# A change to a kernel

A Trainium2 kernel in raw Bass. Each change is traced through the code before it is run; then its result is given, and at the end why.

## The inputs

The reference program's inputs, by name, type and shape:

~~~text
L0_attn_x: float32 [2, 1024, 256]
L0_attn_W_in: float32 [1344, 256]
L0_attn_conv_w: float32 [768, 4]
L0_attn_dt_bias: float32 [64]
L0_attn_A_log: float32 [64]
L0_attn_D: float32 [64]
L0_attn_norm_w: float32 [512]
L0_attn_W_out: float32 [256, 512]
L0_ffn_w_gate: float32 [256, 8]
L0_ffn_w_gate_up: float32 [8, 256, 256]
L0_ffn_w_down: float32 [8, 128, 256]
L0_ffn_w_sh_gate_up: float32 [256, 1024]
L0_ffn_w_sh_down: float32 [512, 256]
L1_attn_w_qkv: float32 [768, 256]
L1_attn_b_qkv: float32 [768]
L1_attn_w_out: float32 [256, 256]
L1_attn_b_out: float32 [256]
L1_ffn_w1: float32 [1024, 256]
L1_ffn_b1: float32 [1024]
L1_ffn_w2: float32 [256, 1024]
L1_ffn_b2: float32 [256]
L2_attn_ln_scale: float32 [256]
L2_attn_ln_bias: float32 [256]
L2_attn_mix_k: float32 [256]
L2_attn_mix_v: float32 [256]
L2_attn_mix_r: float32 [256]
L2_attn_time_first: float32 [256]
L2_attn_time_decay: float32 [256]
L2_attn_Wk: float32 [256, 256]
L2_attn_Wv: float32 [256, 256]
L2_attn_Wr: float32 [256, 256]
L2_attn_Wo: float32 [256, 256]
L2_ffn_wq_gate: int32 [704, 256]
L2_ffn_s_gate: float32 [704]
L2_ffn_wq_up: int32 [704, 256]
L2_ffn_s_up: float32 [704]
L2_ffn_wq_down: int32 [256, 704]
L2_ffn_s_down: float32 [256]
L3_attn_ln1_g: float32 [256]
L3_attn_ln1_b: float32 [256]
L3_attn_ln2_g: float32 [256]
L3_attn_ln2_b: float32 [256]
L3_attn_tm_g: float32 [256]
L3_attn_tm_b: float32 [256]
L3_attn_time_decay: float32 [256]
L3_attn_time_first: float32 [256]
L3_attn_Wk: float32 [256, 256]
L3_attn_Wv: float32 [256, 256]
L3_attn_Wr: float32 [256, 256]
L3_attn_Wo: float32 [256, 256]
L3_attn_bo: float32 [256]
L3_attn_cm_g: float32 [256]
L3_attn_cm_b: float32 [256]
L3_attn_Wck: float32 [256, 1024]
L3_attn_Wcv: float32 [1024, 256]
L3_attn_Wcr: float32 [256, 256]
L3_ffn_router_weight: float32 [8, 256]
L3_ffn_router_bias: float32 [8]
L3_ffn_gate_up_proj: float32 [8, 256, 512]
L3_ffn_gate_up_proj_bias: float32 [8, 512]
L3_ffn_down_proj: float32 [8, 256, 256]
L3_ffn_down_proj_bias: float32 [8, 256]
~~~

## The kernel

This version passes the check below. Parts that the changes do not touch are left out, as marked.

~~~python
from contextlib import ExitStack
import concourse.bass as bass
from concourse import mybir
from concourse.alu_op_type import AluOpType as ALU
F32 = mybir.dt.float32
I32 = mybir.dt.int32
ACT = mybir.ActivationFunctionType
AX = mybir.AxisListType
P = 128
BATCH, SEQ, DIM = 2, 1024, 256
TOKENS = BATCH * SEQ
TILES = TOKENS // P
GROUP = 512
GT = GROUP // P
HALVES = SEQ // GROUP
# ... lines 16 to 20 left out
N_EXP = 8
SHARED = 4
L0_UNITS = SHARED + N_EXP
COLS = [("conv_w", CONV_BLK * CONV_K), ("D", Z_BLK), ("norm_w", Z_BLK), ("b_qkv", 6), ("b1", 8),
# ... lines 25 to 37 left out
COL_AT, N_COLS = offsets(COLS)
ROW_AT, N_ROWS = offsets(ROWS)
L0_ROW_AT, N_L0_ROWS = offsets(L0_ROWS)
class Event:
    def __init__(self, sem, per, credit=0, base=0):
        self.sem, self.per, self.credit, self.base = sem, per, credit, base
    def grant(self, eng):
        eng.sem_inc(self.sem, self.credit)
    def done(self, trip, n=None):
        n = self.per - 1 if n is None else n
        return self.base + self.credit + trip * self.per + n + 1
    def room(self, trip, n=0):
        return self.base + trip * self.per + n + 1
# ... lines 51 to 56 left out
    def wait_filled(self, eng, trip, n):
        eng.wait_ge(self.filled.sem, self.filled.done(trip, n))
def spread(ap, axis, n):
    wide = ap.unsqueeze(axis)
    shape = list(wide.shape)
    shape[axis] = n
    return wide.broadcast_to(shape)
def layer0(nc, mem, ctx, io):
    sb, ps, sem = mem.scoped(ctx, "l0")
    RING = 4
    x, ident, ones = mem.x, mem.ident, mem.ones
    col, row = mem.col, mem.l0_row
    w = mem.l0
    before = sb("before", [P, 1, P])
    after = sb("after", [P, P])
# ... lines 72 to 80 left out
    hT = sb("hT", [P, L0_UNITS, GROUP])
    lg = sb("lg", [P, GT, N_EXP])
# ... lines 83 to 85 left out
    esum = sb("esum", [P, GT])
# ... lines 87 to 109 left out
    bank = [ps(f"l0_b{i}", [P, GROUP]) for i in range(8)]
# ... lines 111 to 171 left out
    def _(pe):
        def mm(out, lhsT, rhs, start=True, stop=True, **kw):
            return nc.tensor.matmul(out, lhsT, rhs, start=start, stop=stop, **kw)
        def down(g, n):
# ... lines 176 to 305 left out
    def _(act):
        act.wait_ge(mem.l0_row_ready, 16)
        nc.scalar.activation(exp_a[:, :], row("A_log"), ACT.Exp).then_inc(expa_ready.sem, 1)
        with act.Fori(0, BATCH) as b:
            with act.Fori(0, HALVES) as half:
# ... lines 311 to 329 left out
                def softplus():
# ... lines 331 to 336 left out
                    nc.scalar.activation(dta[:, :, :], dta[:, :, :], ACT.Ln, bias=1.0).then_inc(soft_ready.sem, 1)
# ... lines 338 to 382 left out
    def _(pool):
# ... lines 384 to 393 left out
        with pool.Fori(0, BATCH) as b:
            with pool.Fori(0, HALVES) as half:
# ... lines 396 to 401 left out
                for c in range(NCH):
                    for k in range(HB):
# ... lines 404 to 408 left out
                        nc.gpsimd.tensor_tensor(r[:, n % RING, :, :], spread(before[:, 0, :], 1, 4),
                                                spread(a[:, c, h0:h0 + 13:4], 2, P), ALU.mult).then_inc(
# ... lines 411 to 415 left out
    def _(dve):
# ... lines 417 to 460 left out
        with dve.Fori(0, BATCH) as b:
# ... lines 462 to 464 left out
            with dve.Fori(0, HALVES) as half:
# ... lines 466 to 519 left out
                for u in range(L0_UNITS):
# ... lines 521 to 524 left out
                    nc.vector.tensor_tensor(hT[:, u, :], sg[:, u % 2, :], bank[5][:, :], ALU.mult).then_inc(
# ... lines 526 to 535 left out
                def take_xs(c):
# ... lines 537 to 541 left out
                    nc.vector.tensor_tensor(wx[:, :].rearrange("p (h e) -> p h e", e=HEAD_P), xs3,
                                            spread(wdt[:, c, :], 2, HEAD_P), ALU.mult)
# ... lines 544 to 551 left out
                def finish_y(c):
                    tok = slice(c * P, (c + 1) * P)
                    dve.wait_ge(y_ready.sem, y_ready.done(g, c))
                    for k in range(Z_BLK):
                        nc.vector.scalar_tensor_tensor(out=yg[:, k, :], in0=xbc[:, k, tok], scalar=col("D", k),
# ... lines 557 to 564 left out
                for c in range(NCH):
                    for k in range(HB):
                        n = c * HB + k
                        dve.wait_ge(e_ready.sem, e_ready.done(g, n))
                        nc.vector.scalar_tensor_tensor(out=e[:, n % RING, :, :], in0=e[:, n % RING, :, :], scalar=1.0,
                                                       in1=spread(cbm[:, c % 2, :], 1, 4), op0=ALU.min,
                                                       op1=ALU.mult).then_inc(m_ready.sem, 1)
                        if k == 0:
                            misc_b.wait_filled(dve, g, off_job(c))
                            nc.vector.tensor_tensor(yoff[:, :].rearrange("p (h e) -> p h e", e=HEAD_P),
                                                    bank[7][:, :].rearrange("p (h e) -> p h e", e=HEAD_P),
                                                    spread(decay[:, 0, c, :], 2, HEAD_P), ALU.mult).then_inc(
# ... lines 577 to 581 left out
                            nc.vector.tensor_tensor(st3, st3, spread(decay[:, 2, c, :], 2, HEAD_P), ALU.mult)
# ... lines 583 to 603 left out
class Jobs:
# ... lines 605 to 619 left out
    def bank(self, job):
        return self.banks[:, self.place[job][0], :]
# ... lines 622 to 626 left out
    def wait_filled(self, eng, trip, job):
        b, n = self.place[job]
        eng.wait_ge(self.filled[b].sem, self.filled[b].done(trip, n))
    def free(self, last, job):
        last.then_inc(self.freed[self.place[job][0]].sem, 1)
HB_TILES = SEQ // P
FFN_BLK = 8
BIT_EPS = 1e-8
def layer1(nc, mem, ctx, io):
    sb, ps, sem = mem.scoped(ctx, "l1")
    x, ident, ones, col, row, w = mem.x, mem.ident, mem.ones, mem.col, mem.row, mem.l1
# ... lines 638 to 645 left out
    hT = sb("hT", [P, FFN_BLK, GROUP])
# ... lines 647 to 659 left out
    for hf in range(HALVES):
# ... lines 661 to 663 left out
        for n in names:
            order.append((n, at % 8))
# ... lines 666 to 677 left out
    jobs = Jobs(mem, banks, BATCH, order)
# ... lines 679 to 701 left out
    def _(pe):
# ... lines 703 to 708 left out
        with pe.Fori(0, BATCH) as b:
            for hf in range(HALVES):
# ... lines 711 to 741 left out
                for t in range(GT // 2):
                    jobs.wait_room(pe, b, ("d", hf, t))
                    for i in range(2):
                        for f in range(FFN_BLK):
                            last = mm(jobs.bank(("d", hf, t))[:, i * DIM:(i + 1) * DIM],
                                      hT[:, f, (2 * t + i) * P:(2 * t + i + 1) * P], w.w2[:, f, :],
# ... lines 748 to 790 left out
    def _(act):
        with act.Fori(0, BATCH) as b:
            for hf in range(HALVES):
# ... lines 794 to 796 left out
                jobs.free(act.drain(), ("xnT", hf, 1))
                for name, dst, base in (("k", kT, 2), ("q", qT, 0)):
                    for m in range(DK):
                        jobs.wait_filled(act, b, (name, hf, m))
                        nc.scalar.activation(dst[:, m, half], jobs.bank((name, hf, m)), ACT.Identity,
                                             bias=col("b_qkv", base + m)).then_inc(kq_ready.sem, 1)
                        jobs.free(act.drain(), (name, hf, m))
                for f in range(FFN_BLK):
                    jobs.wait_filled(act, b, ("f", hf, f))
                    nc.scalar.activation(hT[:, f, :], jobs.bank(("f", hf, f)), ACT.Gelu,
                                         bias=col("b1", f)).then_inc(h_ready.sem, 1)
                    jobs.free(act.drain(), ("f", hf, f))
            def turn(qt):
# ... lines 810 to 816 left out
                jobs.free(act.drain(), ("t", qt, 1))
            def context(hf):
                for k in range(DK):
                    jobs.wait_filled(act, b, ("c", hf, k))
                    nc.scalar.activation(cT[:, k, :], jobs.bank(("c", hf, k)), ACT.Copy).then_inc(c_ready.sem, 1)
                    jobs.free(act.drain(), ("c", hf, k))
            for qt in range(HB_TILES):
# ... lines 824 to 827 left out
                nc.scalar.activation(prob[:, qt % 2, :], banks[:, s0:s0 + 2, :].rearrange("p a k -> p (a k)"),
                                     ACT.Exp, bias=nmax[:, qt % 2, :], scale=1.0 / DIM ** 0.5,
                                     accum_out=prob_sum[:, qt:qt + 1])
                act.drain().then_inc(prob_ready.sem, 1)
                for i in range(2):
                    jobs.free(act.drain(), ("s", qt, i))
                if qt > 0:
                    turn(qt - 1)
                if qt % GT == 0 and qt > 0:
                    context(qt // GT - 1)
            turn(HB_TILES - 1)
            context(HALVES - 1)
    @block.gpsimd
    def _(pool):
        pool.wait_ge(mem.row_ready, 16)
        nc.gpsimd.tensor_tensor(bias_row[:, :], row("b_out"), row("b2"), ALU.add)
        pool.drain()
        with pool.Fori(0, BATCH) as b:
            for hf in range(HALVES):
# ... lines 847 to 851 left out
                nc.gpsimd.tensor_tensor(xg, xg, spread(bias_row[:, :], 1, GT), ALU.add).then_inc(bias_added.sem, 1)
    @block.vector
    def _(dve):
        jobs.grant(dve)
        dve.wait_ge(w.sem, 16 * 4)
        for i, part in enumerate((w.w1, w.w2)):
# ... lines 858 to 868 left out
        for i, part in enumerate((w.w1, w.w2)):
# ... lines 870 to 877 left out
        with dve.Fori(0, BATCH) as b:
            for hf in range(HALVES):
# ... lines 880 to 895 left out
                jobs.free(dve.drain(), ("xnT", hf, 0))
                for t in range(GT // 2):
                    jobs.wait_filled(dve, b, ("v", hf, t))
                    at = hf * GT + 2 * t
                    nc.vector.tensor_tensor(v[:, at:at + 2, :],
                                            jobs.bank(("v", hf, t)).rearrange("p (t d) -> p t d", t=2),
                                            spread(row("b_v"), 1, 2), ALU.add).then_inc(v_ready.sem, 1)
                    jobs.free(dve.drain(), ("v", hf, t))
                dve.wait_ge(bias_added.sem, bias_added.done(b, hf))
                for t in range(GT // 2):
# ... lines 906 to 909 left out
                    jobs.free(last, ("d", hf, t))
            def turn(qt):
# ... lines 912 to 918 left out
                jobs.free(dve.drain(), ("t", qt, 0))
            def project(hf):
# ... lines 921 to 923 left out
                for t in range(GT // 2):
# ... lines 925 to 930 left out
                    jobs.free(last, ("o", hf, t))
            for qt in range(HB_TILES):
# ... lines 933 to 939 left out
                if qt > 0:
                    turn(qt - 1)
                if qt % GT == 0 and qt > 0:
                    project(qt // GT - 1)
            turn(HB_TILES - 1)
# ... lines 945 to 947 left out
Q_BLK = -(-QH // P)
# ... lines 949 to 952 left out
def layer2(nc, mem, ctx, io):
    sb, ps, sem = mem.scoped(ctx, "l2")
    x, ident, ones, col, row, w = mem.x, mem.ident, mem.ones, mem.col, mem.row, mem.l2
# ... lines 956 to 979 left out
    hT = sb("hT", [P, Q_BLK, GROUP])
# ... lines 981 to 986 left out
    jobs = Jobs(mem, banks, BATCH * HALVES, [(n, i % 8) for i, n in enumerate(names)])
# ... lines 988 to 1012 left out
    def _(pe):
        def mm(out, lhsT, rhs, start=True, stop=True):
            return nc.tensor.matmul(out, lhsT, rhs, start=start, stop=stop)
        def turn(g, name, src):
# ... lines 1017 to 1023 left out
        with pe.Fori(0, BATCH) as b:
            with pe.Fori(0, HALVES) as half:
                g = b * HALVES + half
                pe.wait_ge(xn_ready.sem, xn_ready.done(g, 0))
                turn(g, "xnT", xn)
                pe.wait_ge(xn_ready.sem, xn_ready.done(g, 1))
                turn(g, "x2T", x2)
                for i, (name, m) in enumerate((("k", w.k), ("v", w.v), ("r", w.r))):
# ... lines 1032 to 1048 left out
                for t in range(GT // 2):
                    jobs.wait_room(pe, g, ("o", t))
                    for i in range(2):
                        out = jobs.bank(("o", t))[:, i * DIM:(i + 1) * DIM]
                        tok = slice((2 * t + i) * P, (2 * t + i + 1) * P)
                        for u in range(Q_BLK):
                            rows = q_rows(u)
                            mm(out, hT[0:rows, u, tok], w.down[0:rows, u, :], u == 0, False)
# ... lines 1057 to 1060 left out
    def _(act):
        act.wait_ge(mem.col_ready, 16)
        nc.scalar.activation(wdec[:, :], mem.cols[:, COL_AT["time_decay"]:COL_AT["time_decay"] + DK],
                             ACT.Exp).then_inc(decay_exp, 1)
        with act.Fori(0, BATCH) as b:
            with act.Fori(0, HALVES) as half:
# ... lines 1067 to 1069 left out
                jobs.free(act.drain(), ("xnT", 1))
                jobs.wait_filled(act, g, ("x2T", 1))
                act.wait_ge(reset_done.sem, reset_done.done(b))
                nc.scalar.activation(x2T[:, 1, 1:], jobs.bank(("x2T", 1)), ACT.Identity, bias=col("ln_bias", 1),
                                     scale=col("ln_scale", 1)).then_inc(xT_act.sem, 1)
                jobs.free(act.drain(), ("x2T", 1))
                for name, dst in (("k", kk), ("v", vv)):
                    for n in range(DK):
                        jobs.wait_filled(act, g, (name, n))
                        nc.scalar.activation(dst[:, n, :], jobs.bank((name, n)), ACT.Copy).then_inc(kvr_ready.sem, 1)
                        jobs.free(act.drain(), (name, n))
                for n in range(DK):
                    jobs.wait_filled(act, g, ("r", n))
                    nc.scalar.activation(rr[:, n, :], jobs.bank(("r", n)), ACT.Sigmoid).then_inc(kvr_ready.sem, 1)
                    jobs.free(act.drain(), ("r", n))
# ... lines 1085 to 1087 left out
                for u in range(Q_BLK):
# ... lines 1089 to 1091 left out
                    nc.scalar.activation(sg[0:rows, u % 2, :], jobs.bank(("g", u))[0:rows, :], ACT.Silu,
                                         scale=col("s_gate", u)[0:rows, :]).then_inc(silu_ready.sem, 1)
                    jobs.free(act.drain(), ("g", u))
# ... lines 1095 to 1116 left out
    def _(dve):
# ... lines 1118 to 1122 left out
        for lo, hi, rows in ((0, Q_BLK - 1, P), (Q_BLK - 1, Q_BLK, q_rows(Q_BLK - 1))):
            d = w.down[0:rows, lo:hi, :]
# ... lines 1125 to 1127 left out
        for lo, hi, rows in ((0, Q_BLK - 1, P), (Q_BLK - 1, Q_BLK, q_rows(Q_BLK - 1))):
            d = w.down[0:rows, lo:hi, :]
            nc.vector.tensor_tensor(d, d, spread(row("s_down"), 1, hi - lo)[0:rows], ALU.mult)
        dve.drain().then_inc(weights_ready, 1)
        mix0 = COL_AT["mix_k"]
        nc.vector.tensor_scalar(keep[:, :, :].rearrange("p a b -> p (a b)"), mem.cols[:, mix0:mix0 + 3 * DK],
# ... lines 1134 to 1137 left out
        with dve.Fori(0, BATCH) as b:
# ... lines 1139 to 1143 left out
            with dve.Fori(0, HALVES) as half:
# ... lines 1145 to 1163 left out
                jobs.free(dve.drain(), ("xnT", 0))
                jobs.wait_filled(dve, g, ("x2T", 0))
                nc.vector.tensor_scalar(x2T[:, 0, 1:], jobs.bank(("x2T", 0)), col("ln_scale", 0), col("ln_bias", 0),
                                        ALU.mult, ALU.add).then_inc(xT_dve.sem, 1)
                jobs.free(dve.drain(), ("x2T", 0))
                dve.wait_ge(xT_act.sem, xT_act.done(g))
                for i, name in enumerate(("mix_k", "mix_v", "mix_r")):
# ... lines 1171 to 1173 left out
                    for k in range(DK):
                        last = nc.vector.scalar_tensor_tensor(out=mixed[:, i, k, :], in0=x2T[:, k, 1:],
                                                              scalar=col(name, k), in1=part[:, k, :],
# ... lines 1177 to 1189 left out
                for k in range(DK):
                    nc.vector.scalar_tensor_tensor(out=q[:, k, :], in0=kk[:, k, :], scalar=col("time_first", k),
                                                   in1=pmax[:, k, 0:GROUP], op0=ALU.add, op1=ALU.max)
                dve.drain().then_inc(q_ready.sem, 1)
                for k in range(DK):
                    nc.vector.scalar_tensor_tensor(out=e2[:, k, :], in0=kk[:, k, :], scalar=col("time_first", k),
# ... lines 1196 to 1228 left out
                for u in range(Q_BLK):
# ... lines 1230 to 1232 left out
                    nc.vector.scalar_tensor_tensor(out=hT[0:rows, u, :], in0=jobs.bank(("u", u))[0:rows, :],
                                                   scalar=col("s_up", u)[0:rows, :], in1=sg[0:rows, u % 2, :],
                                                   op0=ALU.mult, op1=ALU.mult).then_inc(h_ready.sem, 1)
                    jobs.free(dve.drain(), ("u", u))
                dve.wait_ge(skip_added.sem, skip_added.done(g))
                for t in range(GT // 2):
# ... lines 1239 to 1242 left out
                    jobs.free(last, ("o", t))
                dve.drain()
L3_EPS = 1e-12
LIMIT = 7.0
ALPHA = 1.702
I_BLK = 2
CM_BLK = 8
def layer3(nc, mem, ctx, io):
    sb, ps, sem = mem.scoped(ctx, "l3")
    x, ident, ones, col, row, w = mem.x, mem.ident, mem.ones, mem.col, mem.row, mem.l3
# ... lines 1253 to 1256 left out
    tmp = sb("tmp", [P, GT, DIM])
# ... lines 1258 to 1263 left out
    g_ = sb("g_", [P, I_BLK, GROUP])
    s_ = sb("s_", [P, I_BLK, GROUP])
    u_ = sb("u_", [P, I_BLK, GROUP])
    gs = sb("gs", [P, I_BLK, GROUP])
    hT = sb("hT", [P, 2, I_BLK, GROUP])
# ... lines 1269 to 1271 left out
    lg = sb("lg", [P, GT, N_EXP])
# ... lines 1273 to 1277 left out
    esum = sb("esum", [P, GT])
    comb = sb("comb", [P, HB_TILES, N_EXP])
    combT = sb("combT", [N_EXP, GROUP])
# ... lines 1281 to 1298 stand in the diff
        if step == "norm_x":
            names += [("xnT", n, k) for k in range(DK)] + [("route", n)]
        elif step == "turn_l":
            names += [("xl", n, k) for k in range(DK)]
        elif step == "mix":
            names += [("v", n, k) for k in range(DK)] + [("r", n, k) for k in range(DK)]
        elif step == "hidden":
            for m in range(I_BLK):
                names += [("g", n, m), ("u", n, m)]
        elif step == "down":
            names += [("d", n, t) for t in range(GT // 2)]
        elif step == "time_row":
            names += ["time_row"]
        elif step == "turn":
            names += [("to", n, t) for t in range(GT // 2)]
        elif step == "bias":
            names += [("ct", n)] + [("db", n, t) for t in range(GT // 2)]
        elif step == "turn_c":
            names += [("xc", n, k) for k in range(DK)]
        elif step == "kc":
            names += [("rc", n, t) for t in range(GT // 2)] + [("kc", n, f) for f in range(CM_BLK)]
# ... lines 1320 to 1330 stand in the diff
    xl_ready = Event(sem("l3_xl_ready"), HALVES)
    xnT_dve = Event(sem("l3_xnT_dve"), HALVES)
    xnT_act = Event(sem("l3_xnT_act"), HALVES)
    xlT_dve = Event(sem("l3_xlT_dve"), HALVES)
    xlT_act = Event(sem("l3_xlT_act"), HALVES)
    mix_ready = Event(sem("l3_mix_ready"), HALVES)
    r_ready = Event(sem("l3_r_ready"), HALVES * DK)
    logits_ready = Event(sem("l3_logits_ready"), HALVES)
# ... lines 1339 to 1345 stand in the diff
    vmix_ready = Event(sem("l3_vmix_ready"), 1)
    u_row_ready = Event(sem("l3_u_row_ready"), 1)
    to_ready = Event(sem("l3_to_ready"), HALVES)
# ... lines 1349 to 1360 left out
    def _(pe):
        def mm(out, lhsT, rhs, start=True, stop=True):
            return nc.tensor.matmul(out, lhsT, rhs, start=start, stop=stop)
        def turn(b, name, hf, src, t0):
# ... lines 1365 to 1370 left out
        def norm_x(b, hf):
            pe.wait_ge(xn_ready.sem, xn_ready.done(b, hf))
            turn(b, "xnT", hf, xn, hf * GT)
            pe.wait_ge(xnT_dve.sem, xnT_dve.done(b, hf))
            pe.wait_ge(xnT_act.sem, xnT_act.done(b, hf))
            jobs.wait_room(pe, b, ("route", hf))
            for t in range(GT):
                at = (hf * GT + t) * P
                for k in range(DK):
                    last = mm(jobs.bank(("route", hf))[:, N_EXP * t:N_EXP * (t + 1)], xnT[:, k, at:at + P],
                              w.router[:, k, :], k == 0, k == DK - 1)
            jobs.fill(last, ("route", hf))
        def turn_l(b, hf):
            pe.wait_ge(xl_ready.sem, xl_ready.done(b, hf))
            turn(b, "xl", hf, tmp, 0)
        def mix(b, hf):
# ... lines 1387 to 1397 left out
        def hidden(b, n):
            hf, e = n // N_EXP, n % N_EXP
            for m in range(I_BLK):
                for name, base in (("g", 0), ("u", I_BLK * P)):
# ... lines 1402 to 1407 left out
        def down(b, n):
            e = n % N_EXP
            pe.wait_ge(h_ready.sem, h_ready.done(b, n))
            for t in range(GT // 2):
                jobs.wait_room(pe, b, ("d", n, t))
                for i in range(2):
                    at = (2 * t + i) * P
                    for m in range(I_BLK):
                        last = mm(jobs.bank(("d", n, t))[:, i * DIM:(i + 1) * DIM], hT[:, n % 2, m, at:at + P],
                                  w.down[:, e * I_BLK + m, :], m == 0, m == I_BLK - 1)
                jobs.fill(last, ("d", n, t))
        def time_row(b, _):
            pe.wait_ge(vmix_ready.sem, vmix_ready.done(b))
            jobs.wait_room(pe, b, "time_row")
            for n in range(DK):
                for k in range(DK):
                    last = mm(jobs.bank("time_row")[:, n:n + 1], w.o[:, k, n * P:(n + 1) * P], vmix[:, k:k + 1],
                              k == 0, k == DK - 1)
            jobs.fill(last, "time_row")
        def turn_back(b, hf):
# ... lines 1428 to 1437 left out
        def bias(b, hf):
            pe.wait_ge(comb_ready.sem, comb_ready.done(b, hf))
# ... lines 1440 to 1452 left out
        def turn_c(b, hf):
            pe.wait_ge(xc_ready.sem, xc_ready.done(b, hf))
            turn(b, "xc", hf, tmp, 0)
        def channel_in(b, hf):
# ... lines 1457 to 1466 left out
            for f in range(CM_BLK):
                jobs.wait_room(pe, b, ("kc", hf, f))
                for k in range(DK):
                    last = mm(jobs.bank(("kc", hf, f)), w.ck[:, k, f * P:(f + 1) * P], xcT[:, k, 0:GROUP],
                              k == 0, k == DK - 1)
                jobs.fill(last, ("kc", hf, f))
        def channel_out(b, hf):
            pe.wait_ge(kc_ready.sem, kc_ready.done(b, (hf + 1) * CM_BLK - 1))
            for t in range(GT // 2):
                jobs.wait_room(pe, b, ("vc", hf, t))
                for i in range(2):
                    at = (2 * t + i) * P
                    for f in range(CM_BLK):
                        last = mm(jobs.bank(("vc", hf, t))[:, i * DIM:(i + 1) * DIM], kcT[:, f, at:at + P],
                                  w.cv[:, f, :], f == 0, f == CM_BLK - 1)
# ... lines 1482 to 1489 stand in the diff
            for step, n in PLAN:
                parts[step](b, n)
    @block.scalar
    def _(act):
        act.wait_ge(steps_ready, 1)
        for k in range(DK):
            nc.scalar.activation(dec[:, k, :], xnT[:, 0, :], ACT.Exp, scale=col("l3_time_decay", k))
        act.drain().then_inc(dec_ready, 1)
        def norm_x(b, hf):
            half = slice(hf * GROUP, (hf + 1) * GROUP)
# ... lines 1500 to 1506 stand in the diff
            jobs.wait_filled(act, b, ("xl", hf, 1))
            if hf == 0:
                act.wait_ge(reset_done.sem, reset_done.done(b))
            else:
                act.wait_ge(mix_ready.sem, mix_ready.done(b, 0))
            nc.scalar.activation(xlT[:, 1, 1:], jobs.bank(("xl", hf, 1)), ACT.Identity, bias=col("tm_b", 1),
                                 scale=col("tm_g", 1)).then_inc(xlT_act.sem, 1)
            jobs.free(act.drain(), ("xl", hf, 1))
        def mix(b, hf):
            half = slice(hf * GROUP, (hf + 1) * GROUP)
            for n in range(DK):
                jobs.wait_filled(act, b, ("r", hf, n))
                nc.scalar.activation(rT[:, n, half], jobs.bank(("r", hf, n)), ACT.Sigmoid).then_inc(r_ready.sem, 1)
                jobs.free(act.drain(), ("r", hf, n))
        def hidden(b, n):
            for m in range(I_BLK):
                act.wait_ge(g_ready.sem, g_ready.done(b, n * I_BLK + m))
                nc.scalar.activation(s_[:, m, :], g_[:, m, :], ACT.Sigmoid, scale=ALPHA).then_inc(s_ready.sem, 1)
        def turn(b, hf):
# ... lines 1526 to 1532 left out
        def turn_c(b, hf):
            jobs.wait_filled(act, b, ("xc", hf, 1))
            nc.scalar.activation(xcT[:, 1, 1:], jobs.bank(("xc", hf, 1)), ACT.Identity, bias=col("cm_b", 1),
                                 scale=col("cm_g", 1)).then_inc(xcT_act.sem, 1)
            jobs.free(act.drain(), ("xc", hf, 1))
        def channel_in(b, hf):
            for t in range(GT // 2):
# ... lines 1540 to 1542 left out
                jobs.free(act.drain(), ("rc", hf, t))
            for f in range(CM_BLK):
                jobs.wait_filled(act, b, ("kc", hf, f))
                nc.scalar.activation(kcT[:, f, :], jobs.bank(("kc", hf, f)), ACT.Relu).then_inc(relu_ready.sem, 1)
# ... lines 1547 to 1554 stand in the diff
                parts[step](b, n)
    @block.gpsimd
    def _(pool):
        nc.gpsimd.iota(xnT[:, 0, :], pattern=[[-1, SEQ]], base=SEQ - 1, channel_multiplier=0,
                       allow_small_or_imprecise_dtypes=True).then_inc(steps_ready, 1)
        def power(b, n):
            pool.wait_ge(moments_ready.sem, moments_ready.done(b, n))
            nc.gpsimd.tensor_tensor(rstd[:, :], moments[:, :, 1], mem.neg_half[:, 0:GT], ALU.pow).then_inc(
# ... lines 1563 to 1587 stand in the diff
                parts[step](b, n)
    @block.vector
    def _(dve):
        def normalise(b, n, src, dst, eps):
            for t in range(GT):
                nc.vector.bn_stats(stats[:, t, :], src(t))
            dve.drain()
            for t in range(GT):
                nc.vector.bn_aggr(moments[:, t, :], stats[:, t, :])
            dve.drain()
            nc.vector.tensor_scalar(moments[:, :, 1], moments[:, :, 1], eps, None, ALU.add).then_inc(
                moments_ready.sem, 1)
            dve.wait_ge(rstd_ready.sem, rstd_ready.done(b, n))
            for t in range(GT):
                last = nc.vector.tensor_scalar(dst(t), src(t), moments[:, t, 0:1], rstd[:, t:t + 1],
                                               ALU.subtract, ALU.mult)
            return last
        def affine(buf, gain, shift):
            dve.drain()
            nc.vector.tensor_tensor(buf, buf, spread(row(gain), 1, GT), ALU.mult)
            dve.drain()
            nc.vector.tensor_tensor(buf, buf, spread(row(shift), 1, GT), ALU.add)
            dve.drain()
        def norm_x(b, hf):
            t0, half = hf * GT, slice(hf * GROUP, (hf + 1) * GROUP)
            normalise(b, norm_at["norm_x", hf], lambda t: x[:, b * HB_TILES + t0 + t, :], lambda t: xn[:, t0 + t, :],
                      1e-5).then_inc(xn_ready.sem, 1)
            jobs.wait_filled(dve, b, ("xnT", hf, 0))
            nc.vector.tensor_copy(xnT[:, 0, half], jobs.bank(("xnT", hf, 0))).then_inc(xnT_dve.sem, 1)
            jobs.free(dve.drain(), ("xnT", hf, 0))
        def norm_l(b, hf):
# ... lines 1619 to 1625 stand in the diff
            jobs.free(last, ("route", hf))
            dve.drain()
            nc.vector.tensor_reduce(lmax[:, :], lg[:, :, :], AX.X, ALU.max)
            a, c = spread(lg[:, :, :], 2, N_EXP), spread(lg[:, :, :], 3, N_EXP)
            nc.vector.tensor_tensor(gt[:, :, :, :], a, c, ALU.is_gt)
            nc.vector.tensor_tensor(eq[:, :, :, :], a, c, ALU.is_equal)
            dve.drain()
            nc.vector.tensor_tensor(lg[:, :, :], lg[:, :, :], spread(lmax[:, :], 2, N_EXP), ALU.subtract).then_inc(
                logits_ready.sem, 1)
            nc.vector.tensor_tensor(eq[:, :, :, :], eq[:, :, :, :], spread(mem.lower[:, :, :], 1, GT), ALU.mult)
            dve.drain()
            nc.vector.tensor_tensor(gt[:, :, :, :], gt[:, :, :, :], eq[:, :, :, :], ALU.add)
            dve.drain()
            nc.vector.tensor_reduce(rank[:, :, :], gt[:, :, :, :], AX.X, ALU.add)
            dve.drain()
            nc.vector.tensor_scalar(rank[:, :, :], rank[:, :, :], 2.0, None, ALU.is_lt)
        def turn_l(b, hf):
            t0 = hf * GT
            jobs.wait_filled(dve, b, ("xl", hf, 0))
            nc.vector.tensor_scalar(xlT[:, 0, 1:], jobs.bank(("xl", hf, 0)), col("tm_g", 0), col("tm_b", 0),
                                    ALU.mult, ALU.add).then_inc(xlT_dve.sem, 1)
            jobs.free(dve.drain(), ("xl", hf, 0))
# ... lines 1648 to 1651 left out
            for k in range(DK):
                nc.vector.scalar_tensor_tensor(out=mixT[:, k, :], in0=xlT[:, k, 1:], scalar=col("l3_time_first", k),
# ... lines 1654 to 1657 left out
            cb = comb[:, t0:t0 + GT, :]
            nc.vector.tensor_tensor(cb, le[:, :, :], rank[:, :, :], ALU.mult)
            dve.drain()
            nc.vector.tensor_reduce(esum[:, :], cb, AX.X, ALU.add)
            dve.drain()
            nc.vector.reciprocal(esum[:, :], esum[:, :])
            dve.drain()
            nc.vector.tensor_tensor(cb, cb, spread(esum[:, :], 2, N_EXP), ALU.mult).then_inc(comb_ready.sem, 1)
        def mix(b, hf):
            half = slice(hf * GROUP, (hf + 1) * GROUP)
            dve.drain()
            for k in range(DK):
                jobs.wait_filled(dve, b, ("v", hf, k))
                nc.vector.scalar_tensor_tensor(out=junk[:, :], in0=jobs.bank(("v", hf, k)), scalar=1.0,
                                               in1=dec[:, k, half], op0=ALU.mult, op1=ALU.mult,
                                               accum_out=vm[:, hf, k:k + 1])
                jobs.free(dve.drain(), ("v", hf, k))
        def hidden(b, n):
            e = n % N_EXP
            for m in range(I_BLK):
                jobs.wait_filled(dve, b, ("g", n, m))
                nc.vector.tensor_scalar(g_[:, m, :], jobs.bank(("g", n, m)), col("eb_gate", I_BLK * e + m), LIMIT,
# ... lines 1680 to 1694 stand in the diff
            hf, e = n // N_EXP, n % N_EXP
            for t in range(GT // 2):
                jobs.wait_filled(dve, b, ("d", n, t))
                for i in range(2):
                    tile = hf * GT + 2 * t + i
                    xt = x[:, b * HB_TILES + tile, :]
                    last = nc.vector.scalar_tensor_tensor(
                        out=xt, in0=jobs.bank(("d", n, t))[:, i * DIM:(i + 1) * DIM], scalar=comb[:, tile, e:e + 1],
# ... lines 1703 to 1710 stand in the diff
            bo = COL_AT["bo"]
            last = nc.vector.tensor_tensor(ucol[:, :], jobs.bank("time_row")[:, 0:DK], mem.cols[:, bo:bo + DK],
                                           ALU.add).then_inc(u_row_ready.sem, 1)
            jobs.free(dve.drain(), "time_row")
        def turn(b, hf):
            for t in range(GT // 2):
# ... lines 1717 to 1720 left out
                jobs.free(last, ("to", hf, t))
            dve.drain()
            normalise(b, norm_at["turn", hf], lambda t: x2[:, t, :], lambda t: tmp[:, t, :], L3_EPS)
            affine(tmp[:, :, :], "ln2_g", "ln2_b")
        def norm_c(b, hf):
            xg = x[:, bass.ds(b * HB_TILES + hf * GT, GT), :]
            nc.vector.tensor_tensor(xg, xg, x2[:, :, :], ALU.add)
            normalise(b, norm_at["norm_c", hf], lambda t: tmp[:, t, :], lambda t: tmp[:, t, :], L3_EPS).then_inc(xc_ready.sem, 1)
        def turn_c(b, hf):
            jobs.wait_filled(dve, b, ("xc", hf, 0))
            nc.vector.tensor_scalar(xcT[:, 0, 1:], jobs.bank(("xc", hf, 0)), col("cm_g", 0), col("cm_b", 0),
                                    ALU.mult, ALU.add).then_inc(xcT_dve.sem, 1)
            jobs.free(dve.drain(), ("xc", hf, 0))
        def channel_out(b, hf):
            xg = x[:, bass.ds(b * HB_TILES + hf * GT, GT), :]
            for t in range(GT // 2):
                jobs.wait_filled(dve, b, ("vc", hf, t))
                dve.wait_ge(rc_ready.sem, rc_ready.done(b, hf * GT // 2 + t))
                rt = rc[:, 2 * t:2 * t + 2, :]
                last = nc.vector.tensor_tensor(rt, rt, jobs.bank(("vc", hf, t)).rearrange("p (t d) -> p t d", t=2),
                                               ALU.mult)
                jobs.free(last, ("vc", hf, t))
# ... lines 1743 to 1746 left out
        def bias(b, hf):
            jobs.wait_filled(dve, b, ("ct", hf))
            nc.vector.tensor_copy(combT[:, :], jobs.bank(("ct", hf))[0:N_EXP, :]).then_inc(combT_ready.sem, 1)
            jobs.free(dve.drain(), ("ct", hf))
            for t in range(GT // 2):
                jobs.wait_filled(dve, b, ("db", hf, t))
                xt = x[:, bass.ds(b * HB_TILES + hf * GT + 2 * t, 2), :]
                last = nc.vector.tensor_tensor(xt, xt, jobs.bank(("db", hf, t)).rearrange("p (t d) -> p t d", t=2),
                                               ALU.add)
                jobs.free(last, ("db", hf, t))
# ... lines 1757 to 1768 stand in the diff
            nc.vector.memset(xlT[:, :, 0:1], 0.0)
            nc.vector.memset(xcT[:, :, 0:1], 0.0)
            dve.drain().then_inc(reset_done.sem, 1)
            for step, n in PLAN:
                parts[step](b, n)
# ... lines 1774 to 1782 left out
class Memory(Named):
# ... lines 1784 to 1787 left out
        def sb(name, shape, dt=F32):
            return ctx.enter_context(nc.sbuf_tensor(f"{prefix}_{name}", shape, dt))
        def ps(name, shape, dt=F32):
            return ctx.enter_context(nc.psum_tensor(name, shape, dt))
        def sem(name):
            return self.ctx.enter_context(nc.semaphore(name))
        return sb, ps, sem
    def after_l0(self):
        sb, _, sem = self.scoped(self.ctx, "mid")
# ... lines 1797 to 1802 left out
        w.down = take(Q_BLK, DIM)
        w.sem = sem("w_l2")
# ... lines 1805 to 1808 left out
        w.sem, w.loads = sem("w_l3"), 10
        take = Taker(self.region_a)
        w.gate_up = take(N_EXP * DK, 2 * I_BLK * P)
        w.down = take(N_EXP * I_BLK, DIM)
# ... lines 1813 to 1818 left out
    def load_l2(self, sp, io):
# ... lines 1820 to 1824 left out
        down = w.down.bitcast(I32)
        sp.dma_start(down[:, 0:Q_BLK - 1, :], io["wq_downT"][0:full, :].rearrange("(k p) n -> p k n", p=P)).then_inc(
            w.sem, 16)
        sp.dma_start(down[0:QH - full, Q_BLK - 1, :], io["wq_downT"][full:QH, :]).then_inc(w.sem, 16)
        for part, name in ((w.k, "l2_Wk"), (w.v, "l2_Wv"), (w.r, "l2_Wr"), (w.o, "l2_Wo")):
            sp.dma_start(part, io[name].rearrange("(k p) n -> p k n", p=P)).then_inc(w.sem, 16)
    def load_l3a(self, sp, io):
        w = self.l3
        for part, name in ((w.gate_up, "l3_gate_up"), (w.down, "l3_down"), (w.router, "l3_router")):
# ... lines 1834 to 1840 left out
    def col(self, name, n=0):
        at = COL_AT[name] + n
        return self.cols[:, at:at + 1]
# ... lines 1844 to 1846 left out
    def row(self, name):
        at = ROW_AT[name]
        return self.rows[:, at:at + dict(ROWS)[name]]
def start_up(nc, mem, ctx, io):
    sb, _, sem = mem.scoped(mem.ctx, "all")
    mem.x = sb("x", [P, TILES, DIM])
    mem.ident = sb("ident", [P, P])
    mem.ones = sb("ones", [P, P])
    mem.neg_half = sb("neg_half", [P, TILES])
    mem.lower = sb("lower", [P, N_EXP, N_EXP])
    mem.cols = sb("cols", [P, N_COLS])
    mem.l0_rows = sb("l0_rows", [P, N_L0_ROWS])
    mem.x_ready, mem.col_ready = sem("x_ready"), sem("col_ready")
    mem.l0_row_ready, mem.row_ready = sem("l0_row_ready"), sem("row_ready")
    mem.const_ready, mem.n_const = sem("const_ready"), 1
    mem.region_a = sb("region_a", [P, 13088])
    mem.region_b = sb("region_b", [P, 6144])
# ... lines 1864 to 1869 left out
    w.down = take(L0_UNITS, DIM)
# ... lines 1871 to 1877 left out
    l1.sem = sem("w_l1")
# ... lines 1879 to 1888 left out
    def _(sp):
        for g in range(TILES // GT):
            sp.dma_start(mem.x[:, g * GT:(g + 1) * GT, :], x_d[g]).then_inc(mem.x_ready, 16)
            if g == 0:
                sp.dma_start(w.win, io["W_inT"].rearrange("(k p) n -> p k n", p=P)).then_inc(w.in_sem, 16)
                sp.dma_start(mem.l0_rows[:, :], io["l0_rows"].broadcast_to([P, N_L0_ROWS])).then_inc(mem.l0_row_ready, 16)
                sp.dma_start(mem.cols[:, :], io["cols"]).then_inc(mem.col_ready, 16)
# ... lines 1896 to 1900 left out
        sp.dma_start(w.down[:, SHARED:, :], io["w_down"].rearrange("(e p) n -> p e n", p=P)).then_inc(w.ffn_sem, 16)
        sp.dma_start(w.down[:, 0:SHARED, :], io["w_sh_down"].rearrange("(e p) n -> p e n", p=P)).then_inc(w.ffn_sem, 16)
# ... lines 1903 to 1919 left out
    sem = mem.ctx.enter_context(nc.semaphore("out_written"))
# ... lines 1921 to 1929 left out
        mem = Memory(nc, whole)
# ... lines 1931 to 1940 left out
def lay_out(v):
# ... lines 1942 to 1946 left out
    def rows(*parts):
        return np.ascontiguousarray(np.concatenate([p.reshape(-1) for p in parts]).reshape(1, -1))
# ... lines 1949 to 1952 left out
    parts = {
# ... lines 1954 to 1961 left out
        "eb_gate": blocks(gub[:, 0::2].reshape(-1), 16), "eb_up": blocks(gub[:, 1::2].reshape(-1), 16),
# ... lines 1963 to 1965 left out
    cols = np.ascontiguousarray(np.concatenate([parts[n] for n, _ in COLS], axis=1))
    b_v = v["L1_attn_b_qkv"][2 * DIM:]
    r = {"dt_bias": "L0_attn_dt_bias", "A_log": "L0_attn_A_log", "b_out": "L1_attn_b_out", "b2": "L1_ffn_b2",
         "s_down": "L2_ffn_s_down", "ln1_g": "L3_attn_ln1_g", "ln1_b": "L3_attn_ln1_b",
         "ln2_g": "L3_attn_ln2_g", "ln2_b": "L3_attn_ln2_b", "router_bias": "L3_ffn_router_bias"}
    gate_up = v["L3_ffn_gate_up_proj"]
    apart = np.concatenate([gate_up[:, :, 0::2], gate_up[:, :, 1::2]], axis=2)
    return {
        "x": v["L0_attn_x"].reshape(TOKENS, DIM), "cols": cols, "rows": rows(b_v, *[v[r[n]] for n, _ in ROWS[1:]]),
# ... lines 1975 to 1984 left out
        "l3_Wck": v["L3_attn_Wck"], "l3_Wcv": v["L3_attn_Wcv"], "l3_gate_up": apart.reshape(-1, 2 * I_BLK * P),
# ... lines 1986 to 2001 left out
~~~

## The check

Each version is built for the chip and then run in the instruction-level simulator with its race detector on. The run must end, and the outputs must be finite and agree with the reference within bounds. A version can fail by a data race, a semaphore race, a deadlock, NaN or inf, wrong values, a read of memory that it has not written, or a refusal by the build. The simulator fills memory that was never written with NaN and refuses most reads of bytes that still belong to an earlier tile.

## Change 1, to the kernel above

~~~diff
--- before.py
+++ after.py
@@ -1281,18 +1281,22 @@
     vm = sb("vm", [P, HALVES, DK])
     vmix = sb("vmix", [P, DK])
     ucol = sb("ucol", [P, DK])
+    up_bias = sb("up_bias", [P, N_EXP * I_BLK])
     keep = sb("keep", [P, DK])
     kcT = mem.region_c[:, 0:CM_BLK * GROUP].rearrange("p (a n) -> p a n", a=CM_BLK)
     rT = mem.region_c[:, CM_BLK * GROUP:CM_BLK * GROUP + DK * SEQ].rearrange("p (a n) -> p a n", a=DK)
     banks = ps("l3_banks", [P, 8, GROUP])
     N_UNITS = HALVES * N_EXP
-    PLAN = [("norm_x", 0), ("norm_l", 0), ("hidden", 0), ("turn_l", 0)]
-    extra = {1: [("mix", 0), ("norm_x", 1)], 2: [("norm_l", 1)], 3: [("turn_l", 1)], 4: [("mix", 1)],
-             5: [("time_row", 0)], 6: [("turn", 0)], 7: [("norm_c", 0)], 8: [("turn_c", 0), ("bias", 0)],
-             9: [("kc", 0)], 10: [("vc", 0), ("turn", 1)], 11: [("norm_c", 1)], 12: [("turn_c", 1)],
-             13: [("kc", 1)], 14: [("bias", 1)], 15: [("vc", 1)]}
+    PLAN = [("norm_x", 0), ("norm_l", 0), ("hidden", 0), ("norm_m", 0), ("activate", 0)]
+    extra = {1: [("mix", 0), ("norm_x", 1)], 2: [("norm_l", 1)], 3: [("norm_m", 1)], 4: [("turn_l", 1)],
+             5: [("mix", 1)], 6: [("time_row", 0)], 7: [("turn", 0)], 8: [("norm_c", 0)],
+             9: [("turn_c", 0), ("bias", 0)], 10: [("kc", 0)], 11: [("vc", 0), ("turn", 1)], 12: [("norm_c", 1)],
+             13: [("turn_c", 1), ("bias", 1)], 14: [("kc", 1)], 15: [("vc", 1)]}
     for n in range(1, N_UNITS):
-        PLAN += [("hidden", n), ("down", n - 1)] + extra[n]
+        PLAN.append(("hidden", n))
+        if n == 1:
+            PLAN.append(("turn_l", 0))
+        PLAN += [("down", n - 1), *extra[n], ("activate", n)]
     PLAN.append(("down", N_UNITS - 1))
     names = []
     for step, n in PLAN:
@@ -1320,11 +1324,9 @@
         elif step == "vc":
             names += [("vc", n, t) for t in range(GT // 2)]
     jobs = Jobs(mem, banks, BATCH, [(n, i % 8) for i, n in enumerate(names)])
-    norm_at, NORMS = {}, 0
-    for step, n in PLAN:
-        if step in ("norm_x", "norm_l", "turn", "norm_c"):
-            norm_at[step, n] = NORMS
-            NORMS += 2 if step == "norm_l" else 1
+    norm_steps = [(step, n) for step, n in PLAN if step in ("norm_x", "norm_l", "norm_m", "turn", "norm_c")]
+    norm_at = {step: i for i, step in enumerate(norm_steps)}
+    NORMS = len(norm_steps)
     moments_ready = Event(sem("l3_moments_ready"), NORMS)
     rstd_ready = Event(sem("l3_rstd_ready"), NORMS)
     xn_ready = Event(sem("l3_xn_ready"), HALVES)
@@ -1339,7 +1341,6 @@
     exp_ready = Event(sem("l3_exp_ready"), HALVES)
     comb_ready = Event(sem("l3_comb_ready"), HALVES)
     g_ready = Event(sem("l3_g_ready"), N_UNITS * I_BLK)
-    u_ready = Event(sem("l3_u_ready"), N_UNITS * I_BLK)
     s_ready = Event(sem("l3_s_ready"), N_UNITS * I_BLK)
     gs_ready = Event(sem("l3_gs_ready"), N_UNITS * I_BLK)
     h_ready = Event(sem("l3_h_ready"), N_UNITS)
@@ -1482,8 +1483,8 @@
                 jobs.fill(last, ("vc", hf, t))
         def nothing(b, n):
             pass
-        parts = {"norm_x": norm_x, "norm_l": nothing, "turn_l": turn_l, "mix": mix, "hidden": hidden, "down": down,
-                 "time_row": time_row, "turn": turn_back, "norm_c": nothing, "turn_c": turn_c, "kc": channel_in,
+        parts = {"norm_x": norm_x, "norm_l": nothing, "norm_m": nothing, "turn_l": turn_l, "mix": mix,
+                 "hidden": hidden, "activate": nothing, "down": down, "time_row": time_row, "turn": turn_back, "norm_c": nothing, "turn_c": turn_c, "kc": channel_in,
                  "vc": channel_out, "bias": bias}
         pe.wait_ge(w.sem, 16 * w.loads)
         with pe.Fori(0, BATCH) as b:
@@ -1500,7 +1501,7 @@
             jobs.wait_filled(act, b, ("xnT", hf, 1))
             nc.scalar.activation(xnT[:, 1, half], jobs.bank(("xnT", hf, 1)), ACT.Copy).then_inc(xnT_act.sem, 1)
             jobs.free(act.drain(), ("xnT", hf, 1))
-        def norm_l(b, hf):
+        def norm_m(b, hf):
             act.wait_ge(logits_ready.sem, logits_ready.done(b, hf))
             nc.scalar.activation(le[:, :, :], lg[:, :, :], ACT.Exp).then_inc(exp_ready.sem, 1)
         def turn_l(b, hf):
@@ -1547,8 +1548,8 @@
                 jobs.free(act.drain(), ("kc", hf, f))
         def nothing(b, n):
             pass
-        parts = {"norm_x": norm_x, "norm_l": norm_l, "turn_l": turn_l, "mix": mix, "hidden": hidden,
-                 "down": nothing, "time_row": nothing, "turn": turn, "norm_c": nothing, "turn_c": turn_c,
+        parts = {"norm_x": norm_x, "norm_l": nothing, "norm_m": norm_m, "turn_l": turn_l, "mix": mix,
+                 "hidden": hidden, "activate": nothing, "down": nothing, "time_row": nothing, "turn": turn, "norm_c": nothing, "turn_c": turn_c,
                  "kc": channel_in, "vc": nothing, "bias": nothing}
         with act.Fori(0, BATCH) as b:
             for step, n in PLAN:
@@ -1563,25 +1564,20 @@
                 rstd_ready.sem, 1)
         def one_norm(step):
             return lambda b, hf: power(b, norm_at[step, hf])
-        def norm_l(b, hf):
-            for i in range(2):
-                power(b, norm_at["norm_l", hf] + i)
         def hidden(b, n):
             for m in range(I_BLK):
                 i = n * I_BLK + m
-                pool.wait_ge(u_ready.sem, u_ready.done(b, i))
                 pool.wait_ge(s_ready.sem, s_ready.done(b, i))
-                nc.gpsimd.tensor_tensor(gs[:, m, :], g_[:, m, :], s_[:, m, :], ALU.mult)
-                nc.gpsimd.tensor_scalar(u_[:, m, :], u_[:, m, :], -LIMIT, 1.0, ALU.max, ALU.add)
-                pool.drain().then_inc(gs_ready.sem, 1)
+                nc.gpsimd.tensor_tensor(gs[:, m, :], g_[:, m, :], s_[:, m, :], ALU.mult).then_inc(gs_ready.sem, 1)
         def channel_in(b, hf):
             for f in range(CM_BLK):
                 pool.wait_ge(relu_ready.sem, relu_ready.done(b, hf * CM_BLK + f))
                 nc.gpsimd.tensor_tensor(kcT[:, f, :], kcT[:, f, :], kcT[:, f, :], ALU.mult).then_inc(kc_ready.sem, 1)
         def nothing(b, n):
             pass
-        parts = {"norm_x": one_norm("norm_x"), "norm_l": norm_l, "turn_l": nothing, "mix": nothing,
-                 "hidden": hidden, "down": nothing, "time_row": nothing, "turn": one_norm("turn"),
+        parts = {"norm_x": one_norm("norm_x"), "norm_l": one_norm("norm_l"),
+                 "norm_m": one_norm("norm_m"), "turn_l": nothing, "mix": nothing,
+                 "hidden": hidden, "activate": nothing, "down": nothing, "time_row": nothing, "turn": one_norm("turn"),
                  "norm_c": one_norm("norm_c"), "turn_c": nothing, "kc": channel_in, "vc": nothing, "bias": nothing}
         with pool.Fori(0, BATCH) as b:
             for step, n in PLAN:
@@ -1619,7 +1615,8 @@
             t0 = hf * GT
             normalise(b, norm_at["norm_l", hf], lambda t: xn[:, t0 + t, :], lambda t: tmp[:, t, :], L3_EPS)
             affine(tmp[:, :, :], "ln1_g", "ln1_b")
-            normalise(b, norm_at["norm_l", hf] + 1, lambda t: tmp[:, t, :], lambda t: tmp[:, t, :], L3_EPS).then_inc(xl_ready.sem, 1)
+        def norm_m(b, hf):
+            normalise(b, norm_at["norm_m", hf], lambda t: tmp[:, t, :], lambda t: tmp[:, t, :], L3_EPS).then_inc(xl_ready.sem, 1)
             jobs.wait_filled(dve, b, ("route", hf))
             last = nc.vector.tensor_tensor(lg[:, :, :], jobs.bank(("route", hf))[:, 0:GT * N_EXP].rearrange(
                 "p (t e) -> p t e", e=N_EXP), spread(row("router_bias"), 1, GT), ALU.add)
@@ -1680,15 +1677,14 @@
                                         ALU.add, ALU.min).then_inc(g_ready.sem, 1)
                 jobs.free(dve.drain(), ("g", n, m))
                 jobs.wait_filled(dve, b, ("u", n, m))
-                nc.vector.tensor_scalar(u_[:, m, :], jobs.bank(("u", n, m)), col("eb_up", I_BLK * e + m), LIMIT,
-                                        ALU.add, ALU.min).then_inc(u_ready.sem, 1)
+                nc.vector.tensor_scalar(u_[:, m, :], jobs.bank(("u", n, m)), up_bias[:, I_BLK * e + m:I_BLK * e + m + 1],
+                                        LIMIT + 1.0, ALU.add, ALU.min)
                 jobs.free(dve.drain(), ("u", n, m))
-            if n == 0:
-                activate(b, 0)
         def activate(b, n):
             for m in range(I_BLK):
                 dve.wait_ge(gs_ready.sem, gs_ready.done(b, n * I_BLK + m))
-                last = nc.vector.tensor_tensor(hT[:, n % 2, m, :], u_[:, m, :], gs[:, m, :], ALU.mult)
+                last = nc.vector.scalar_tensor_tensor(out=hT[:, n % 2, m, :], in0=u_[:, m, :], scalar=1.0 - LIMIT,
+                                                      in1=gs[:, m, :], op0=ALU.max, op1=ALU.mult)
             last.then_inc(h_ready.sem, 1)
             dve.drain()
         def down(b, n):
@@ -1703,8 +1699,6 @@
                         in1=xt, op0=ALU.mult, op1=ALU.add)
                 jobs.free(last, ("d", n, t))
             dve.drain()
-            if n + 1 < N_UNITS:
-                activate(b, n + 1)
         def time_row(b, _):
             nc.vector.tensor_tensor(vmix[:, :], vm[:, 0, :], vm[:, 1, :], ALU.add).then_inc(vmix_ready.sem, 1)
             jobs.wait_filled(dve, b, "time_row")
@@ -1757,12 +1751,15 @@
             dve.drain()
         def nothing(b, n):
             pass
-        parts = {"norm_x": norm_x, "norm_l": norm_l, "turn_l": turn_l, "mix": mix, "hidden": hidden, "down": down,
+        parts = {"norm_x": norm_x, "norm_l": norm_l, "norm_m": norm_m, "turn_l": turn_l, "mix": mix,
+                 "hidden": hidden, "activate": activate, "down": down,
                  "time_row": time_row, "turn": turn, "norm_c": norm_c, "turn_c": turn_c, "kc": nothing,
                  "vc": channel_out, "bias": bias}
         jobs.grant(dve)
         tf = COL_AT["l3_time_first"]
         nc.vector.tensor_scalar(keep[:, :], mem.cols[:, tf:tf + DK], -1.0, 1.0, ALU.mult, ALU.add)
+        eb = COL_AT["eb_up"]
+        nc.vector.tensor_scalar(up_bias[:, :], mem.cols[:, eb:eb + N_EXP * I_BLK], 1.0, None, ALU.add)
         dve.wait_ge(mem.row_ready, 16)
         dve.wait_ge(dec_ready, 1)
         with dve.Fori(0, BATCH) as b:
~~~

### Trace

1. Hunks in order.
 - `up_bias`: a new [P, 16] SBUF buffer. `PLAN` is re-ordered: `norm_m` and `activate` become steps, `turn_l` 0 moves to just after `hidden` 1, and the extras shift.
 - `norm_at`: one slot per norm step, with `norm_m` counted.
 - `u_ready` is removed.
 - PE parts: `norm_m` and `activate` are `nothing`.
 - ACT: the Exp of `lg` moves to `norm_m`.
 - Pool: `norm_l` becomes two single `power` steps; the `u_` clamp and the drain go; `gs_ready` is raised by the multiply.
 - DVE: `norm_l` is split; `hidden` writes `u_` with `up_bias`; `activate` clamps and multiplies into `hT`; `down` no longer calls `activate`; `up_bias` is set before the loop.

2. Are `up_bias` and its operands sound? `mem.cols` is read beside the existing `keep` line. The write precedes the loop, where `dve.drain().then_inc(reset_done.sem, 1)` runs before any `hidden`. The largest slice is I_BLK*7+1 = 15, inside 16. The first scalar is a [P, 1] pointer and the second an immediate; the Trainium skill allows a pointer scalar with an fp32 immediate. There is one PSUM tensor input, and the output is in SBUF. Closed.

3. Arithmetic: the old value was max(min(u+b, 7), -7) + 1. The new one is min(u+b+1, 8), then max with -6. These are equal, so the values agree.

4. `u_`, `g_`, `s_` and `gs` without `u_ready`. DVE writes `u_[:, m, :]` and then runs `jobs.free(dve.drain(), ("u", n, m))`. `activate(n)` on the same engine reads `u_` later. Pool no longer touches `u_`, so no wait for it is lost. `hidden(n+1)` follows `activate(n)`, which waited for both `gs_ready` counts of n and ends in `dve.drain()`. So Pool has finished with `g_` and `s_` before `g_` is rewritten, and `gs` has been read before `g_ready` of n+1 can lead to a new `gs`. For n = 0 the waits are counts 1 and 2 above the base; for n = 15 they are 31 and 32, which fits per = 32. Closed.

5. `hT[:, n % 2]`: `activate(2)` writes slot 0, last read by PE `down(0)`. DVE passed `down(0)` in trip 1, waiting for both `d` jobs to be filled. For n = 15, slot 1 was read by `down(13)`, consumed in trip 14. Across batches, `down(15)` ends the plan. Closed.

6. Does the new order block? In trip 0 DVE runs norm_x, norm_l, hidden 0, norm_m, activate 0. Pool runs power, power, hidden 0, power, and ACT runs norm_x, hidden 0, Exp. Pool's hidden 0 needs ACT's hidden 0, which needs DVE's hidden 0, which needs PE's hidden 0. None of them waits for a later step. `norm_m` needs `route`, filled inside PE `norm_x`. PE `turn_l` 0 needs `xl_ready` from `norm_m` 0, already behind. In a middle trip, n = 9, PE `bias` 0 waits for `comb_ready`, set in trip 1. In trip 15, `vc` 1 needs `kc` 1 of trip 14. No cycle is found in the printed lines.

7. `norm_at`: both the DVE and Pool use the same `PLAN` order, with one `moments_ready` and one `rstd_ready` per norm step: norm_x, norm_l, norm_m, turn and norm_c times two gives 10. `normalise` increments once per call. Counts agree.

8. `tmp` across the split: `norm_l` 0 ends in `affine`, whose last line is `dve.drain()`. `hidden` 0 does not touch `tmp`, and `norm_m` 0 normalises it. `norm_l` 1 (trip 2) rewrites `tmp` after `mix` 0 on DVE waited for `("v", 0, k)`, which PE fills after the `xl` transposes; the Trainium skill says matmuls complete in program order. Closed. `rank`, left undrained by `norm_m`, is followed by drains in `activate` and `hidden`. Closed.

9. `comb` at the new place of `turn_l` 0. The trip-1 order on DVE is hidden 1, `turn_l` 0, `down` 0. The last instruction of `turn_l` is `nc.vector.tensor_tensor(cb, cb, spread(esum[:, :], 2, N_EXP), ALU.mult).then_inc(comb_ready.sem, 1)`, and `def mix` follows it at once. No drain comes after the write. `down` 0 then runs `jobs.wait_filled(dve, b, ("d", n, t))`, and its first instruction reads `scalar=comb[:, tile, e:e + 1]`, tile 0, expert 0: bytes just written. Is anything between them an ordering?

10. The old order was `turn_l` 0, `hidden` 1, `down` 0, and `hidden` 1 carries four `dve.drain()` calls. Those stood between write and read; now they stand before the write. The only candidate left is the wait on `("d", 0, 0)`. PE raises it after its own `down` 0, which waits for `h_ready` of 0 (DVE `activate` 0, before the write) and for room in the bank.

11. Which bank? Job numbers: xnT 0, 1; route 2; hidden 0 takes 3 to 6; hidden 1 takes 7 to 10; xl 11, 12; d 13, 14. Job 13 is in bank 5, previously job 5, `("g", 0, 1)`; job 14 is in bank 6, previously `("u", 0, 1)`. Both were freed in `hidden` 0. The earlier PE steps, `hidden` 1 and `turn_l` 0, hang on banks 7, 0, 1, 2, 3 and 4, freed by `norm_x`, `norm_m` and `hidden` 0, and on `xl_ready`. None needs the end of DVE `turn_l` 0. PE's wait for `comb_ready` stands in `bias`, trip 9. So the `d` wait can be met before `comb` has landed.

12. Does queue order on DVE cover it? The Trainium skill's VectorE page says it does not: between consecutive DVE operations without a semaphore, a [P, 1] statistic used as the next one's per-partition scalar is read stale. The `comb` write and the scalar read have this form. The accesses are unordered, in both batches.

13. Remaining neighbours: `turn_l` 1 (trip 4) is followed by `activate` 4, which drains before `down` 4. `bias` ends in `dve.drain()`, and `activate` 9 or 13 drains again before the next `down`. `mix` begins with `dve.drain()`, and `vm` is drained inside its loop. Lines 1743-1746 at the end of `channel_out` are left out and are not needed. No second fault is found.

14. Weighing: the splits, counts, clamp and slots close. The one open finding is read-after-write on `comb` between `turn_l` 0 and `down` 0, present on every schedule because no drain separates them and the `d` wait does not cover the `comb` write. The values may come out stale too, but the detector meets the unordered pair at that access. The forecast is a data race on `comb`.

Verdict before the run: it fails with a data race (chance of passing: 6 in 100).

### Result

The version failed with a data race.

~~~text
RaceCondition: Single-core race (core 0)
READ(l3_comb) without proper synchronization with prior op WRITE(l3_comb) which is DVE instruction #1554, but this READ is only synchronized with DVE instructions through #1553.
Prior Instruction I-6558 : DVE TensorTensor out=[dt.float32@l3_comb_set:[[64, 128], [1, 32]]] in=[dt.float32@l3_comb_set:[[64, 128], [1, 32]], dt.float32@l3_esum_set:[[4, 128], [1, 4], [0, 8]]] op=AluOpType.mult  update:S[l3_comb_ready]++1
Current Instruction I-6562 : DVE TensorScalarPtr wait:S[psum_filled5]>=R[DVE_tmp_6559] out=[dt.float32@all_x_set:R[DVE_tmp_6381][[4096, 128], [1, 256]]] in=[dt.float32@l3_banks_set+2560:[[4096, 128], [1, 256]], dt.float32@l3_comb_set:[[64, 128], [1, 1]], dt.float32@all_x_set:R[DVE_tmp_6381][[4096, 128], [1, 256]]] op0=AluOpType.mult reverse0=False op1=AluOpType.add reverse1=False apply_transpose=False is_tensor_scalar_addr=False is_scalar_tensor_tensor=True is_tensor_tensor_scan=False negate_second_output=False 
~~~

## Trying a fix

Steps 9 to 12 found it: write #1554 (I-6558) is `turn_l`'s multiply into `l3_comb`; I-6562 is `down`'s scalar read, synchronized through #1553 and waiting only on `psum_filled5`, job 13. A drain ending `turn_l` is needed; it orders the write before any later DVE reader.

~~~diff
--- before.py
+++ after.py
@@ -1661,4 +1661,5 @@
             dve.drain()
             nc.vector.tensor_tensor(cb, cb, spread(esum[:, :], 2, N_EXP), ALU.mult).then_inc(comb_ready.sem, 1)
+            dve.drain()
         def mix(b, hf):
             half = slice(hf * GROUP, (hf + 1) * GROUP)
~~~

The drain stands after the last write of `comb` and before `down` 0, in both batches, so the read comes after a completed write. It raises no semaphore, so no count of `comb_ready` or the job events moves, and it waits only for DVE's own work, so it closes no cycle. The remaining risk is a later fault that the first stop hid, in the shifted steps or in left-out lines. Passing is likely. Chance of passing: 88 in 100.

The patched version deadlocked.

~~~text
DeadlockException: Deadlock detected!
simulate(): machine quiescent with 32 timeline(s) still parked — deadlock:
  Core 0: ACT waits for DVE, DVE waits for PE, PE waits for ACT.
  The program has branches, so an instruction said to be still to come may never run.
  Core 0: ACT is stuck at I-5890 (Activation, kernel.py:1525)
~~~

### A second try, on top of the first

The race on `comb` is gone; a fault it hid now shows. Line 1525, counted from the hunk at 1501, is ACT's Sigmoid in `hidden`, which waits for `g_ready` from DVE. Numbering the jobs on from step 11, `route` 1 is job 21, in bank 5; `hidden` 3 takes 28 to 31, so ("u", 3, 0), job 29, needs that bank. Only DVE's `norm_m` 1 frees `route` 1, and the change put it in trip 3, behind `hidden` 3. DVE waits there for job 29, PE for bank 5. PE is said to wait for ACT, likely because ACT frees later jobs of that bank. With that free in it and these job numbers, `norm_m` 1 must precede `hidden` 3. Moving `norm_l` 1 to trip 1 and `norm_m` 1 to trip 2 keeps the split. `route` 0 needs nothing: job 10 follows `norm_m` 0.

~~~diff
--- before.py
+++ after.py
@@ -1289,5 +1289,5 @@
     N_UNITS = HALVES * N_EXP
     PLAN = [("norm_x", 0), ("norm_l", 0), ("hidden", 0), ("norm_m", 0), ("activate", 0)]
-    extra = {1: [("mix", 0), ("norm_x", 1)], 2: [("norm_l", 1)], 3: [("norm_m", 1)], 4: [("turn_l", 1)],
+    extra = {1: [("mix", 0), ("norm_x", 1), ("norm_l", 1)], 2: [("norm_m", 1)], 3: [], 4: [("turn_l", 1)],
              5: [("mix", 1)], 6: [("time_row", 0)], 7: [("turn", 0)], 8: [("norm_c", 0)],
              9: [("turn_c", 0), ("bias", 0)], 10: [("kc", 0)], 11: [("vc", 0), ("turn", 1)], 12: [("norm_c", 1)],
~~~

`norm_m` 1 now frees bank 5 in trip 2, before `hidden` 3 asks for it. Neither moved step adds a job, so job numbers stay, and `norm_at` follows `PLAN` on DVE and Pool. `norm_l` 1 rewrites `tmp` after `mix` 0 waited for the `v` jobs, and reads `xn` after the drain of `norm_x` 1. Every other printed job is freed in the step that fills it. The left-out lines remain the risk; passing is likely. Chance of passing: 88 in 100.

The patched version passed the check.

The last run ended cleanly: neither the race nor the deadlock came back (it was not run on a chip). The patch cures both and keeps the split. With the drain alone the run deadlocked; the `PLAN` line was not tested alone. The first try's "is needed" is too strict: a drain at the start of `down` would order that pair as well. For `turn_l` 1 the drain adds order already given by `activate` 4. Trip 1 now holds three extras and trip 3 none. The second try's reading of the bank wait assumes the left-out body of `wait_room` and the left-out lines of PE's `hidden`.

## Why change 1 failed

Two rules decide the case. By the page that step 12 names, queue order does not make a same-engine read-after-write safe. Before the change the drains of `hidden` 1 lay between write and read. That page measured stale [P, 1] scalar operands on trn2, so such a read can be stale on a chip too; this pair was not run on one.

In a bank ring, a job must be freed before its consumer waits for the bank's next job or for anything that depends on that job, later PE work included; unsplit, `norm_l` 1 did so in trip 2.

The trace in hindsight. The forecast was right for the first fault: steps 9 to 12 decided it.

Step 6, "No cycle is found in the printed lines", and step 13, "No second fault is found", are false. The run of the first try deadlocked where the split had put the free of `("route", 1)` behind DVE `hidden` 3. The race had stopped the first run before that point. The patched version frees that bank in trip 2.

Step 14's claim that the splits close, and its "one open finding", fall too. Step 11 is wrong on bank 7 alone: job 7 is that bank's first job of the batch, so its room comes from the grant or from the previous batch, not from `norm_x`, `norm_m` or `hidden` 0; its conclusion stands.

To carry over. When steps of a plan are re-ordered, check which drains or waits ordered each same-engine write before its next read. Also renumber the bank ring, and check that each bank is freed before the consumer waits on the bank's next job or on anything that depends on it.
